# A change to a kernel

A Trainium2 kernel in raw Bass. Each change is traced through the code before it is run; then its result is given, and at the end why.

## The inputs

From the reference program:

~~~python
kernel_name = 'mk_metaformer_d1_conv_nchw1024_r4_c70659'
~~~

The reference program's inputs, by name, type and shape:

~~~text
x: float32 [8, 256, 32, 32]
L0_conv_in_proj_w: float32 [768, 256]
L0_conv_in_proj_b: float32 [768]
L0_conv_dw_w: float32 [256, 1, 3]
L0_conv_dw_b: float32 [256]
L0_conv_dbc_w: float32 [34, 256]
L0_conv_dbc_b: float32 [34]
L0_conv_A_log: float32 [2, 8]
L0_conv_Dparam: float32 [2]
L0_conv_mobius: float32 [2, 4]
L0_conv_out_proj_w: float32 [256, 256]
L0_conv_out_proj_b: float32 [256]
L0_ffn_gate_w: float32 [256, 8]
L0_ffn_gate_b: float32 [8]
L0_ffn_expert_w: float32 [8, 256, 256]
L0_ffn_expert_b: float32 [8, 256]
~~~

## The kernel

This version passes the check below. Parts that the changes do not touch are left out, as marked.

~~~python
from contextlib import ExitStack
import concourse.bass as bass
from concourse import mybir
F32 = mybir.dt.float32
F32R = mybir.dt.float32r
I32 = mybir.dt.int32
U32 = mybir.dt.uint32
ALU = mybir.AluOpType
ACT = mybir.ActivationFunctionType
AX = mybir.AxisListType
P = 128
SUB = 64
BIG = 1e30
GATE_MIN = 0.1
class Signal:
    def __init__(self, sem, per, start):
        self.sem, self.per, self.start = sem, per, start
    def at(self, unit, k):
        return unit * self.per + k + self.start
class Steps:
    def __init__(self, engine, counts, unit):
        self.engine, self.counts, self.unit, self.k = engine, counts, unit, 0
    def did(self, instruction):
        instruction.then_inc(self.counts.sem, 1)
        self.k += 1
    def settle(self):
        self.engine.wait_ge(self.counts.sem, self.counts.at(self.unit, self.k))
    def end(self):
        assert self.k == self.counts.per, (self.k, self.counts.per)
def metaformer(nc, x, in_w, in_b, dw_w, dw_b, dbc_w, dbc_b, a_log, d_par, mobius, out_w, out_b,
               gate_w, gate_b, exp_w, exp_b, out):
    NB, C, H, W = x.shape
    N = H * W
    HEADS, S = a_log.shape
    E = gate_w.shape[1]
    KC = C // P
    NT = N // P
    MI = in_w.shape[0] // P
    GB = 4
    NG = NB // GB
    ST = HEADS * GB
    R = 1 + 2 * S
    RW = P + R
    HALF = N // 2
    TPH = HALF // P
# ... lines 46 to 48 left out
    rows_d = nc.dram_tensor("rows_scratch", (NG * NT, ST, P, RW), F32).ap()
    y_d = nc.dram_tensor("y_scratch", (NG * NT, ST, P, P), F32).ap()
    rg_d = nc.dram_tensor("res_gate_scratch", (NB, P, 2 * KC * N), F32).ap()
    bc_d = nc.dram_tensor("bc_scratch", (2, S * ST, 6, P + SUB), F32).ap()
    with ExitStack() as ctx:
        def sb(name, shape, dt=F32):
            return ctx.enter_context(nc.sbuf_tensor(name, shape, dt))
        def sem(name):
            return ctx.enter_context(nc.semaphore(name))
        counted = []
        SMALL = 8
        def signal(name, per, start=1):
            counted.append(Signal(sem(name), per, start))
            return counted[-1]
# ... lines 63 to 66 left out
        wgate = [sb(f"wgate{v}", [P, KC, E], F32R) for v in "hl"]
# ... lines 68 to 76 left out
        gateb = sb("gateb", [P, E])
        expb = sb("expb", [E, C])
# ... lines 79 to 81 left out
        ident = sb("ident", [P, P])
# ... lines 83 to 85 left out
        before = sb("before", [P, P])
# ... lines 87 to 130 left out
        soft = [sb(f"soft{i}", [P, 3, TPH, E]) for i in range(2)]
        softs = sb("softs", [P, 3, TPH])
        wt = sb("wt", [E, HALF])
        bank = [ctx.enter_context(nc.psum_tensor(f"bank{i}", [P, 512], F32)) for i in range(8)]
        win_raw = xin[:, :, :].rearrange("p k n -> p (k n)")[:, 0:MI * C].rearrange("p (m c) -> p m c", c=C)
        wout_raw = xin[:, :, :].rearrange("p k n -> p (k n)")[:, MI * C:(MI + KC) * C].rearrange("p (m c) -> p m c", c=C)
        wexp_raw = ee[:, :, :].rearrange("p s n -> p (s n)").rearrange("p (j c) -> p j c", c=C)
# ... lines 138 to 143 left out
        ttm = [v.rearrange("p (t c) -> p t c", c=C)
               for v in (xf[:, 0, :], ysb[0][:, :, :].rearrange("p s n -> p (s n)"))]
        xn3 = xf[:, 1, :].rearrange("p (t c) -> p t c", c=C)
        zh, zl = (v[:, :, 0:HALF] for v in (xh, xl))
        rlf = rl[:, :, :].rearrange("p q n -> p (q n)")
        x3h, x3l = ((v[:, :, HALF:2 * HALF],
                     rlf[:, i * KC * HALF:(i + 1) * KC * HALF].rearrange("p (k n) -> p k n", k=KC))
                    for i, v in enumerate((xh, xl)))
        osb = stage[:, :, :].rearrange("p t c -> p (t c)")[:, 0:KC * HALF].rearrange("p (k n) -> p k n", k=KC)
# ... lines 153 to 211 left out
        gathered = [signal(f"gathered{i}", 16 * HEADS * TPH, start=16) for i in range(2)]
        idx3_ready = signal("idx3_ready", 1)
        idx3_step = signal("idx3_step", 3)
        t3_full = [signal(f"t3_full{i}", 3) for i in range(2)]
        t3_free = [signal(f"t3_free{i}", 2) for i in range(2)]
        m3_full = [signal(f"m3_full{i}", 3) for i in range(2)]
        m3_free = [signal(f"m3_free{i}", 3) for i in range(2)]
        r3_full = [signal(f"r3_full{i}", E // 2 + (i < KC)) for i in range(TPH)]
        r3_free = [signal(f"r3_free{i}", E // 2 + (i < KC)) for i in range(TPH)]
        y_gated = signal("y_gated", KC)
        z_ready = signal("z_ready", KC)
        zh_ready = signal("zh_ready", KC)
        zl_ready = signal("zl_ready", KC)
# ... lines 225 to 230 left out
        soft_exp = signal("soft_exp", 1)
        w3_ready = signal("w3_ready", 1)
        out_stored = signal("out_stored", 16)
        dve3 = signal("dve3", 2 * TPH + 1 + 8)
        dve3_ffn = signal("dve3_ffn", TPH * (E // 2))
        block = ctx.enter_context(nc.Block())
        CHUNKS = NG * NT
        A_BANK, B_BANK, SY_BANK = 4, 5, 6
        def bc(ap, axis, n):
            shape = list(ap.shape)
            shape.insert(axis, n)
            return ap.unsqueeze(axis).broadcast_to(shape)
        def part_waits(engine):
            engine.sem_inc(parted, 1)
        def split3(hi_lo_w, hi_lo_x):
            return ((hi_lo_w[0], hi_lo_x[0]), (hi_lo_w[0], hi_lo_x[1]), (hi_lo_w[1], hi_lo_x[0]))
        @block.sync
        def _(sync):
            sync.dma_start(win_raw, in_w.rearrange("(m p) c -> p m c", p=P)).then_inc(win_in, 16)
            sync.dma_start(wout_raw, out_w.rearrange("(m p) c -> p m c", p=P)).then_inc(win_in, 16)
            sync.dma_start(dbcraw[:, :], dbc_w).then_inc(win_in, 16)
            for dst, src in (
                (mob[:, :, :].rearrange("p h q -> p (h q)"), mobius.rearrange("h q -> (h q)").partition_broadcast(P)),
                (inb[:, :], in_b.rearrange("(m p) -> p m", p=P)),
                (dww[:, :, :], dw_w.rearrange("(k p) o t -> p k (o t)", p=P)),
                (dwb[:, :], dw_b.rearrange("(k p) -> p k", p=P)),
                (dbcb[:, :, :].rearrange("p h r -> p (h r)"), dbc_b.partition_broadcast(P)),
                (acol[:, :, :].rearrange("p h s -> p (h s)"), a_log.rearrange("h s -> (h s)").partition_broadcast(P)),
                (gateraw[:, :, :], gate_w.rearrange("(k p) e -> p k e", p=P)),
                (expb[:, :], exp_b),
            ):
                sync.dma_start(dst, src).then_inc(small_in, 16)
            sync.dma_start(wexp_raw, exp_w.rearrange("e (k p) d -> p (e k) d", p=P)).then_inc(wexp_in, 16)
            sync.wait_ge(weights_t, 6)
            with sync.Fori(0, NB) as b:
                sync.wait_ge(tb_full[1].sem, tb_full[1].at(b, 0))
                sync.dma_start(xin[:, :, :], x_v[b]).then_inc(xin_ready.sem, 16)
                sync.wait_ge(gate_ready.sem, gate_ready.at(b, 1))
                sync.dma_start(rg_d[b], rg[:, :, :].rearrange("p k n -> p (k n)")).then_inc(rg_stored.sem, 16)
            sync.wait_ge(scattered.sem, scattered.at(NB, 0))
            with sync.Fori(0, CHUNKS // 2) as u:
                for par in range(2):
                    q = 2 * u + par
                    sync.wait_ge(sy_free[1].sem, sy_free[1].at(q, 0))
                    sync.dma_start(xr[par][:, :, :], rows_d[q].rearrange("s r c -> r s c")).then_inc(
                        xr_ready[par].sem, 16)
                    sync.wait_ge(a_free.sem, a_free.at(q, 2))
                    sync.dma_start(bc_d[par], r6[:, :, :].bitcast(F32)).then_inc(bc_stored.sem, 16)
                    sync.wait_ge(bc_stored.sem, bc_stored.at(q, 16))
                    part_waits(sync)
                    sync.wait_ge(b_full.sem, b_full.at(q, 0))
                    for g in range(4):
                        sync.dma_start(rl[32 * g:32 * g + 6, :, :].bitcast(F32),
                                       bc_d[par, 16 * g:16 * g + 16].rearrange("q r c -> r q c")).then_inc(
                            rl_ready.sem, 16)
                    sync.wait_ge(sy_free[0].sem, sy_free[0].at(q, 2))
                    sync.wait_ge(sy_free[1].sem, sy_free[1].at(q, 2))
                    sync.dma_start(y_d[q].rearrange("s r c -> r s c"), ysb[par][:, :, :]).then_inc(
                        y_stored[par].sem, 16)
            sync.wait_ge(rg_stored.sem, rg_stored.at(NB, 0))
            sync.dma_start(rg[:, :, :].rearrange("p k n -> p (k n)"), rg_d[0]).then_inc(rg3_ready.sem, 16)
            sync.dma_start(xin[:, :, :], x_v[0]).then_inc(x3_ready.sem, 16)
            def batch3(b, ahead):
                if ahead:
                    sync.wait_ge(z_ready.sem, z_ready.at(2 * b + 2, 0))
                    sync.dma_start(rg[:, :, :].rearrange("p k n -> p (k n)"), rg_d[b + 1]).then_inc(
                        rg3_ready.sem, 16)
                    sync.wait_ge(t_ready.sem, t_ready.at(2 * b + 2, 0))
                    sync.dma_start(xin[:, :, :], x_v[b + 1]).then_inc(x3_ready.sem, 16)
                for hf in range(2):
                    for k in range(KC):
                        sync.wait_ge(r3_free[k].sem, r3_free[k].at(2 * b + hf, E // 2 + 1))
                    sync.dma_start(out_v[b, :, :, hf * HALF:(hf + 1) * HALF], osb).then_inc(out_stored.sem, 16)
            with sync.Fori(0, NB - 1) as b:
                batch3(b, True)
            batch3(NB - 1, False)
            sync.wait_ge(out_stored.sem, out_stored.at(2 * NB, 0))
        @block.gpsimd
        def _(pool):
            pool.dma_start(outb[:, :], out_b.rearrange("(k p) -> p k", p=P)).then_inc(scattered.sem, 16)
            pool.dma_start(gateb[:, :], gate_b.partition_broadcast(P)).then_inc(gathered[0].sem, 16)
            pool.dma_start(dpar[:, :], d_par.partition_broadcast(P)).then_inc(gathered[1].sem, 16)
            pool.memset(ident[:, :], 0.0).then_inc(pool_setup, 1)
            for m in (cumu, cuml, before):
                pool.memset(m[:, :], 1.0).then_inc(pool_setup, 1)
# ... lines 316 to 378 left out
            def gather(b, hf):
                pool.wait_ge(idx3_ready.sem, idx3_ready.at(b, 1))
                part_waits(pool)
                for t in range(hf * TPH, (hf + 1) * TPH):
                    for h in range(HEADS):
                        pool.indirect_dma_start(
                            out=xtm[:, t, h * P:(h + 1) * P], out_offset=None,
                            in_=y_d.rearrange("q s r c -> (q s r) c"),
                            in_offset=bass.IndirectOffsetOnAxis(ap=idxu[:, h, t:t + 1], axis=0)).then_inc(
                            gathered[hf].sem, 16)
            def front3(b, hf, ahead):
                v = 2 * b + hf
                cols = slice(hf * HALF, (hf + 1) * HALF)
                for k in range(KC):
                    pool.wait_ge(y_gated.sem, y_gated.at(v, k + 1))
                    pool.tensor_tensor(z[:, k, :], z[:, k, :], rg[:, k, cols], ALU.add).then_inc(z_ready.sem, 1)
                for k in range(KC):
                    pool.wait_ge(zh_ready.sem, zh_ready.at(v, k + 1))
                    pool.tensor_tensor(zl[:, k, :], z[:, k, :], zh[:, k, :].bitcast(F32),
                                       ALU.subtract).then_inc(zl_ready.sem, 1)
                if ahead:
                    gather(b + 1, hf)
            gather(0, 0)
# ... lines 402 to 410 left out
        def _(act):
# ... lines 412 to 416 left out
            act.wait_ge(wexp_in, 16)
            act.activation(wexp[0][:, :, :], wexp_raw, ACT.Copy).then_inc(act_setup, 1)
            act.wait_ge(det_ready, 1)
            act.activation(cx[:, 11, :, 0], cx[:, 10, :, 0], ACT.Sqrt).then_inc(act_setup, 1)
            act.wait_ge(pads_done, 2)
            with act.Fori(0, NB) as b:
                for f in range(4):
                    act.wait_ge(tb_full[f % 2].sem, tb_full[f % 2].at(b, f // 2 + 1))
                    act.activation(xtm[:, 2 * f:2 * f + 2, :].rearrange("p t c -> p (t c)"), bank[f % 2][:, :],
                                   ACT.Copy).then_inc(tb_free[f % 2].sem, 1)
                act.wait_ge(stats_done.sem, stats_done.at(b, 1))
                act.activation(std[:, :], mv[:, :, 1], ACT.Sqrt).then_inc(std_done.sem, 1)
# ... lines 429 to 455 left out
            with act.Fori(0, CHUNKS) as q:
# ... lines 457 to 462 left out
                for i in range(2):
# ... lines 464 to 466 left out
                    act.activation(r6[:, 3 * i:3 * i + 3:2, P:P + SUB],
                                   bc(bank[A_BANK][0:S * ST, P + o:P + o + SUB], 1, 2),
                                   ACT.Copy).then_inc(rows_hi.sem, 1)
                act.wait_ge(args_ready.sem, args_ready.at(q, 1))
                act.activation(args[:, :, :], args[:, :, :], ACT.Exp).then_inc(exp_args.sem, 1)
# ... lines 472 to 474 left out
                act.activation(cwt[:, :], bank[A_BANK][:, 0:P], ACT.Copy)
                act.activation(dec[:, :], bank[A_BANK][:, P:P + 1], ACT.Copy).then_inc(a_free.sem, 1)
                act.wait_ge(dist_ready.sem, dist_ready.at(q, 1))
                act.wait_ge(k_ready.sem, k_ready.at(q, 0))
# ... lines 479 to 484 left out
            def front3(v, par):
                for k in range(KC):
                    act.wait_ge(z_ready.sem, z_ready.at(v, k + 1))
                    act.activation(zh[:, k, :], z[:, k, :], ACT.Copy).then_inc(zh_ready.sem, 1)
                for m in range(KC):
                    act.wait_ge(m3_full[m].sem, m3_full[m].at(v, 1))
                    act.activation(tcm[:, m, :], bank[2 + m][:, :], ACT.Silu,
                                   bias=outb[:, m:m + 1]).then_inc(m3_free[m].sem, 1)
                for f in range(2):
                    act.wait_ge(t3_full[f].sem, t3_full[f].at(v, 2))
                    act.activation(ttm[par][:, 2 * f:2 * f + 2, :].rearrange("p t c -> p (t c)"), bank[f][:, :],
                                   ACT.Copy).then_inc(t3_free[f].sem, 1)
                act.wait_ge(stats3.sem, stats3.at(v, 1))
                act.activation(std[:, 0:TPH], mv[:, 0:TPH, 1], ACT.Sqrt).then_inc(std3.sem, 1)
                for k in range(KC):
                    act.wait_ge(t3_full[k].sem, t3_full[k].at(v, 3))
                    act.activation(x3h[par][:, k, :], bank[k][:, :], ACT.Copy).then_inc(x3h_ready.sem, 1)
                act.wait_ge(soft_in.sem, soft_in.at(v, 1))
                act.activation(soft[par][:, 1], soft[par][:, 0], ACT.Exp).then_inc(soft_exp.sem, 1)
            def step3(v, par, ahead):
                act.wait_ge(m3_full[1].sem, m3_full[1].at(v, 2))
                act.activation(wt[:, :], bank[3][0:E, :], ACT.Copy).then_inc(m3_free[1].sem, 1)
                if ahead:
                    front3(v + 1, 1 - par)
                act.wait_ge(out_stored.sem, out_stored.at(v, 0))
                for k in range(KC):
                    act.wait_ge(r3_full[k].sem, r3_full[k].at(v, E // 2 + 1))
                    act.activation(osb[:, k, :], bank[4 + k][:, :], ACT.Copy).then_inc(r3_free[k].sem, 1)
            front3(0, 0)
            with act.Fori(0, NB - 1) as b:
                step3(2 * b, 0, True)
# ... lines 516 to 519 left out
        def _(pe):
# ... lines 521 to 640 left out
            def transpose_tiles(dst, src):
                for i in range(TPH):
                    last = pe.transpose(dst[:, i * P:(i + 1) * P], src(i), ident[:, :])
                return last
            def y_by_channels(b, hf):
                pe.wait_ge(gathered[hf].sem, gathered[hf].at(b + 1, 0))
                for k in range(KC):
                    pe.wait_ge(t3_free[k].sem, t3_free[k].at(2 * b + hf, 0))
                    transpose_tiles(bank[k], lambda i: xtm[:, TPH * hf + i, k * P:(k + 1) * P]).then_inc(
                        t3_full[k].sem, 1)
            def out_proj(v):
                pe.wait_ge(zl_ready.sem, zl_ready.at(v, KC))
                for m in range(KC):
                    pe.wait_ge(m3_free[m].sem, m3_free[m].at(v, 0))
                    for n, (w, x_) in enumerate(split3(wout, (zh, zl))):
                        for k in range(KC):
                            last = pe.matmul(bank[2 + m][:, :], w[:, k, m * P:(m + 1) * P], x_[:, k, :],
                                             start=(n + k == 0), stop=(n + k == 3))
                    last.then_inc(m3_full[m].sem, 1)
            def t_by_tokens(v):
                pe.wait_ge(t_ready.sem, t_ready.at(v, KC))
                for f in range(2):
                    pe.wait_ge(y_gated.sem, y_gated.at(v, f + 1))
                    for i in range(2):
                        t = 2 * f + i
                        for k in range(KC):
                            last = pe.transpose(bank[f][:, (KC * i + k) * P:(KC * i + k + 1) * P],
                                                tcm[:, k, t * P:(t + 1) * P], ident[:, :])
                    last.then_inc(t3_full[f].sem, 1)
            def normalised_by_channels(v):
                pe.wait_ge(xn3_ready.sem, xn3_ready.at(v, TPH))
                for k in range(KC):
                    pe.wait_ge(t3_free[k].sem, t3_free[k].at(v, 1))
                    transpose_tiles(bank[k], lambda i: xn3[:, i, k * P:(k + 1) * P]).then_inc(t3_full[k].sem, 1)
            def logits(v, par):
                for k in range(KC):
                    pe.wait_ge(t3_free[k].sem, t3_free[k].at(v, 2))
                pe.wait_ge(m3_free[0].sem, m3_free[0].at(v, 1))
                for i in range(TPH):
                    for n, (w, x_) in enumerate(split3(wgate, (x3h[par], x3l[par]))):
                        for k in range(KC):
                            last = pe.matmul(bank[2][:, i * E:(i + 1) * E], x_[:, k, i * P:(i + 1) * P],
                                             w[:, k, :], start=(n + k == 0), stop=(n + k == 3))
                last.then_inc(m3_full[0].sem, 1)
            def weights_by_experts(v, par):
                pe.wait_ge(w3_ready.sem, w3_ready.at(v, 1))
                pe.wait_ge(m3_free[1].sem, m3_free[1].at(v, 1))
                transpose_tiles(bank[3][0:E, :], lambda i: soft[par][:, 2, i, :]).then_inc(m3_full[1].sem, 1)
            def weighted_biases(v):
                pe.wait_ge(m3_free[0].sem, m3_free[0].at(v, 2))
                pe.wait_ge(m3_free[1].sem, m3_free[1].at(v, 2))
                for f in range(2):
                    for i in range(2):
                        t = 2 * f + i
                        last = pe.matmul(bank[2 + f][:, i * C:(i + 1) * C], wt[:, t * P:(t + 1) * P], expb[:, :],
                                         start=True, stop=True)
                    last.then_inc(m3_full[f].sem, 1)
            def experts(v, par, lo, hi):
                for n8 in range(lo, hi):
                    ep, i = divmod(n8, TPH)
                    pe.wait_ge(r3_free[i].sem, r3_free[i].at(v, ep))
                    for n, (w, x_) in enumerate(split3(wexp, (x3h[par], x3l[par]))):
                        for k in range(KC):
                            last = pe.matmul(bank[4 + i][:, :], x_[:, k, i * P:(i + 1) * P],
                                             w[:, 2 * ep * KC + k:2 * ep * KC + k + KC + 1:KC, :],
                                             start=(n + k == 0), stop=(n + k == 3))
                    last.then_inc(r3_full[i].sem, 1)
            def result_by_channels(v, par):
                for k in range(KC):
                    for i in range(TPH):
                        pe.wait_ge(r3_free[i].sem, r3_free[i].at(v, E // 2))
                    transpose_tiles(bank[4 + k], lambda i: ttm[par][:, i, k * P:(k + 1) * P]).then_inc(
                        r3_full[k].sem, 1)
            def step3(b, hf, ahead):
                v, par = 2 * b + hf, hf
                nb, nhf = (b, 1) if hf == 0 else (b + 1, 0)
                if ahead:
                    y_by_channels(nb, nhf)
                experts(v, par, 0, 1)
                weights_by_experts(v, par)
                experts(v, par, 1, 3)
                weighted_biases(v)
                experts(v, par, 3, 4)
                if ahead:
                    out_proj(v + 1)
                experts(v, par, 4, 7)
                if ahead:
                    t_by_tokens(v + 1)
                experts(v, par, 7, 11)
                if ahead:
                    normalised_by_channels(v + 1)
                experts(v, par, 11, 13)
                if ahead:
                    logits(v + 1, 1 - par)
                experts(v, par, 13, 16)
                result_by_channels(v, par)
            y_by_channels(0, 0)
            out_proj(0)
            t_by_tokens(0)
            normalised_by_channels(0)
            logits(0, 0)
            with pe.Fori(0, NB - 1) as b:
                step3(b, 0, True)
                step3(b, 1, True)
            step3(NB - 1, 0, True)
            step3(NB - 1, 1, False)
        @block.vector
        def _(dve):
            own = Steps(dve, dve_setup, 0)
            def tt(out, a, b, op):
                own.did(dve.tensor_tensor(out, a, b, op))
                own.settle()
            def ts(out, a, s1, s2, op0, op1=ALU.bypass):
                own.did(dve.tensor_scalar(out, a, s1, s2, op0, op1))
                own.settle()
# ... lines 756 to 808 left out
            def coef(i):
                return bc(mob[:, :, i], 2, NT)
# ... lines 811 to 1015 left out
            def next_rows(b):
                dve.wait_ge(idx3_ready.sem, idx3_ready.at(b, 1))
                dve.tensor_scalar(batch_no[:, :], batch_no[:, :], 1.0, None, ALU.add).then_inc(idx3_step.sem, 1)
                dve.wait_ge(idx3_step.sem, idx3_step.at(b, 1))
                dve.tensor_scalar(jump[:, :], batch_no[:, :], float(GB), float(NT * ST * P - GB * P), ALU.is_equal,
                                  ALU.mult).then_inc(idx3_step.sem, 1)
                dve.wait_ge(idx3_step.sem, idx3_step.at(b, 2))
                dve.tensor_scalar(idxf[:, :, :], idxf[:, :, :], jump[:, :], float(P), ALU.add, ALU.add).then_inc(
                    idx3_step.sem, 1)
                dve.wait_ge(idx3_step.sem, idx3_step.at(b, 3))
                for hf in range(2):
                    dve.wait_ge(gathered[hf].sem, gathered[hf].at(b + 1, 0))
                dve.tensor_copy(idxu[:, :, :], idxf[:, :, :]).then_inc(idx3_ready.sem, 1)
            def gate_y(b, hf):
                v = 2 * b + hf
                dve.wait_ge(rg3_ready.sem, rg3_ready.at(b, 16))
                dve.wait_ge(zl_ready.sem, zl_ready.at(v, 0))
                for k in range(KC):
                    dve.wait_ge(t3_full[k].sem, t3_full[k].at(v, 1))
                    dve.tensor_tensor(z[:, k, :], bank[k][:, :], rg[:, KC + k, hf * HALF:(hf + 1) * HALF],
                                      ALU.mult).then_inc(y_gated.sem, 1)
            def residual(b, hf):
                v = 2 * b + hf
                dve.wait_ge(x3_ready.sem, x3_ready.at(b, 16))
                for k in range(KC):
                    dve.wait_ge(m3_free[k].sem, m3_free[k].at(v, 1))
                    dve.tensor_tensor(tcm[:, k, :], tcm[:, k, :], xin[:, k, hf * HALF:(hf + 1) * HALF],
                                      ALU.add).then_inc(t_ready.sem, 1)
            def normalise(own, v, par):
                for i in range(TPH):
                    dve.wait_ge(t3_free[i // 2].sem, t3_free[i // 2].at(v, 1))
                    own.did(dve.bn_stats(bst[:, i, :], ttm[par][:, i, :]))
                own.settle()
                part_waits(dve)
                for i in range(TPH):
                    own.did(dve.bn_aggr(mv[:, i, :], bst[:, i, :]))
                own.settle()
                dve.tensor_scalar(mv[:, 0:TPH, 1], mv[:, 0:TPH, 1], eps_t, None, ALU.add).then_inc(stats3.sem, 1)
                dve.wait_ge(std3.sem, std3.at(v, 1))
                own.did(dve.reciprocal(rstd[:, 0:TPH], std[:, 0:TPH]))
                own.settle()
                for i in range(TPH):
                    dve.tensor_scalar(xn3[:, i, :], ttm[par][:, i, :], mv[:, i, 0:1], rstd[:, i:i + 1],
                                      ALU.subtract, ALU.mult).then_inc(xn3_ready.sem, 1)
            def low_part(v, par):
                for k in range(KC):
                    dve.wait_ge(x3h_ready.sem, x3h_ready.at(v, k + 1))
                    dve.tensor_tensor(x3l[par][:, k, :], bank[k][:, :], x3h[par][:, k, :].bitcast(F32),
                                      ALU.subtract).then_inc(t3_free[k].sem, 1)
            def softmax_in(own, v, par):
                sf = soft[par]
                dve.wait_ge(m3_full[0].sem, m3_full[0].at(v, 2))
                dve.tensor_tensor(sf[:, 0], bank[2][:, 0:TPH * E].rearrange("p (t e) -> p t e", e=E),
                                  bc(gateb[:, :], 1, TPH), ALU.add).then_inc(m3_free[0].sem, 1)
                dve.wait_ge(m3_free[0].sem, m3_free[0].at(v, 2))
                own.did(dve.tensor_reduce(softs[:, 0, :], sf[:, 0], AX.X, ALU.max))
                own.settle()
                dve.tensor_tensor(sf[:, 0], sf[:, 0], bc(softs[:, 0, :], 2, E), ALU.subtract).then_inc(
                    soft_in.sem, 1)
            def softmax_out(own, v, par):
                sf = soft[par]
                dve.wait_ge(soft_exp.sem, soft_exp.at(v, 1))
                own.did(dve.tensor_reduce(softs[:, 0, :], sf[:, 1], AX.X, ALU.add))
                own.settle()
                own.did(dve.reciprocal(softs[:, 1, :], softs[:, 0, :]))
                own.settle()
                own.did(dve.tensor_tensor(sf[:, 1], sf[:, 1], bc(softs[:, 1, :], 2, E), ALU.mult))
                own.settle()
                own.did(dve.scalar_tensor_tensor(sf[:, 1], sf[:, 1], GATE_MIN, sf[:, 1], ALU.is_ge, ALU.mult))
                own.settle()
                own.did(dve.tensor_reduce(softs[:, 0, :], sf[:, 1], AX.X, ALU.add))
                own.settle()
                own.did(dve.scalar_tensor_tensor(softs[:, 0, :], softs[:, 0, :], 0.0, softs[:, 0, :],
                                                 ALU.is_equal, ALU.add))
                own.settle()
                own.did(dve.reciprocal(softs[:, 1, :], softs[:, 0, :]))
                own.settle()
                dve.tensor_tensor(sf[:, 2], sf[:, 1], bc(softs[:, 1, :], 2, E), ALU.mult).then_inc(w3_ready.sem, 1)
            def add_biases(v, par):
                for i in range(TPH):
                    dve.wait_ge(r3_free[i].sem, r3_free[i].at(v, 1))
                for f in range(2):
                    tiles = ttm[par][:, 2 * f:2 * f + 2, :].rearrange("p t c -> p (t c)")
                    dve.wait_ge(m3_full[f].sem, m3_full[f].at(v, 3))
                    dve.tensor_tensor(tiles, tiles, bank[2 + f][:, :], ALU.add).then_inc(m3_free[f].sem, 1)
            def add_experts(v, par, pair):
                units = [divmod(n8, TPH) for n8 in (2 * pair, 2 * pair + 1)]
                for ep, i in units:
                    dve.wait_ge(r3_full[i].sem, r3_full[i].at(v, ep + 1))
                    if ep:
                        dve.wait_ge(r3_free[i].sem, r3_free[i].at(v, ep))
                    if ep == 1 and i % 2 == 0:
                        dve.wait_ge(m3_free[i // 2].sem, m3_free[i // 2].at(v, 3))
                    dve.scalar_tensor_tensor(ttm[par][:, i, :], bank[4 + i][:, 0:C],
                                             soft[par][:, 2, i, 2 * ep:2 * ep + 1], ttm[par][:, i, :],
                                             ALU.mult, ALU.add).then_inc(dve3_ffn.sem, 1)
                for n, (ep, i) in enumerate(units):
                    dve.wait_ge(dve3_ffn.sem, dve3_ffn.at(v, 2 * pair + n + 1))
                    dve.scalar_tensor_tensor(ttm[par][:, i, :], bank[4 + i][:, C:2 * C],
                                             soft[par][:, 2, i, 2 * ep + 1:2 * ep + 2], ttm[par][:, i, :],
                                             ALU.mult, ALU.add).then_inc(r3_free[i].sem, 1)
            def step3(b, hf, ahead, rows_ahead):
                v, par = 2 * b + hf, hf
                nb, nhf = (b, 1) if hf == 0 else (b + 1, 0)
                own = Steps(dve, dve3, v + 1)
                dve.wait_ge(w3_ready.sem, w3_ready.at(v, 1))
                add_experts(v, par, 0)
                if ahead:
                    gate_y(nb, nhf)
                add_experts(v, par, 1)
                add_biases(v, par)
                if rows_ahead:
                    next_rows(nb)
                add_experts(v, par, 2)
                if ahead:
                    residual(nb, nhf)
                add_experts(v, par, 3)
                if ahead:
                    normalise(own, v + 1, 1 - par)
                add_experts(v, par, 4)
                add_experts(v, par, 5)
                if ahead:
                    low_part(v + 1, 1 - par)
                add_experts(v, par, 6)
                if ahead:
                    softmax_in(own, v + 1, 1 - par)
                add_experts(v, par, 7)
                if ahead:
                    softmax_out(own, v + 1, 1 - par)
                    own.end()
            own = Steps(dve, dve3, 0)
            gate_y(0, 0)
            next_rows(0)
            residual(0, 0)
            normalise(own, 0, 0)
            low_part(0, 0)
            softmax_in(own, 0, 0)
            softmax_out(own, 0, 0)
            own.end()
            with dve.Fori(0, NB - 1) as b:
                step3(b, 0, True, False)
# ... lines 1157 to 1159 left out
_INS = ['x', 'L0_conv_in_proj_w', 'L0_conv_in_proj_b', 'L0_conv_dw_w', 'L0_conv_dw_b', 'L0_conv_dbc_w',
        'L0_conv_dbc_b', 'L0_conv_A_log', 'L0_conv_Dparam', 'L0_conv_mobius', 'L0_conv_out_proj_w',
        'L0_conv_out_proj_b', 'L0_ffn_gate_w', 'L0_ffn_gate_b', 'L0_ffn_expert_w', 'L0_ffn_expert_b']
def kernel(**inputs):
# ... lines 1164 to 1169 left out
    for name in _INS:
        a = _np.ascontiguousarray(inputs[name])
        arrays[f"in_{name}"] = a
        args.append(nc.dram_tensor(f"in_{name}", a.shape, _mybir.dt.from_np(a.dtype), kind="ExternalInput").ap())
    out = nc.dram_tensor("out_0", inputs["x"].shape, _mybir.dt.float32, kind="ExternalOutput").ap()
# ... lines 1175 to 1178 left out
~~~

## The check

Each version is built for the chip and then run in the instruction-level simulator with its race detector on. The run must end, and the outputs must be finite and agree with the reference within bounds. A version can fail by a data race, a semaphore race, a deadlock, NaN or inf, wrong values, a read of memory that it has not written, or a refusal by the build. The simulator fills memory that was never written with NaN and refuses most reads of bytes that still belong to an earlier tile. The race detector takes semaphore waits and drains, with what follows from them, as order. Queue order serves between TensorE's matmuls and transposes, except in the row-tile case below; on another engine it does not order a compute instruction's write after an earlier compute instruction's read, whatever the distance. It also counts as data races, when nothing orders them, two engines on one PSUM bank and 32-partition quadrant, reads included; two matmuls from different row tiles of one tiling mode into one bank and quadrant; and two Pool instructions in which different Q7 cores both read or both write the same 16 partitions, the cores being counted from each operand's start partition. A wait on an engine's compute instruction covers its earlier compute instructions. Most reads of SBUF or PSUM bytes last written under another tensor's name are refused, padding included.

## Change 1, to the kernel above

~~~diff
--- before.py
+++ after.py
@@ -131,6 +131,7 @@
         soft = [sb(f"soft{i}", [P, 3, TPH, E]) for i in range(2)]
         softs = sb("softs", [P, 3, TPH])
         wt = sb("wt", [E, HALF])
+        lgt = sb("lgt", [E, HALF])
         bank = [ctx.enter_context(nc.psum_tensor(f"bank{i}", [P, 512], F32)) for i in range(8)]
         win_raw = xin[:, :, :].rearrange("p k n -> p (k n)")[:, 0:MI * C].rearrange("p (m c) -> p m c", c=C)
         wout_raw = xin[:, :, :].rearrange("p k n -> p (k n)")[:, MI * C:(MI + KC) * C].rearrange("p (m c) -> p m c", c=C)
@@ -212,12 +213,21 @@
         gathered = [signal(f"gathered{i}", 16 * HEADS * TPH, start=16) for i in range(2)]
         idx3_ready = signal("idx3_ready", 1)
         idx3_step = signal("idx3_step", 3)
-        t3_full = [signal(f"t3_full{i}", 3) for i in range(2)]
-        t3_free = [signal(f"t3_free{i}", 2) for i in range(2)]
-        m3_full = [signal(f"m3_full{i}", 3) for i in range(2)]
-        m3_free = [signal(f"m3_free{i}", 3) for i in range(2)]
-        r3_full = [signal(f"r3_full{i}", E // 2 + (i < KC)) for i in range(TPH)]
-        r3_free = [signal(f"r3_free{i}", E // 2 + (i < KC)) for i in range(TPH)]
+        res_full = [signal(f"res_full{i}", 1) for i in range(2)]
+        res_free = [signal(f"res_free{i}", 1) for i in range(2)]
+        y_full = [signal(f"y_full{i}", 1) for i in range(2)]
+        wt_full = signal("wt_full", 1)
+        wt_ready = signal("wt_ready", 1)
+        bias_full = [signal(f"bias_full{i}", 1) for i in range(2)]
+        bias_added = [signal(f"bias_added{i}", 1) for i in range(2)]
+        t_full = [signal(f"t_full{i}", 1) for i in range(2)]
+        t_copied = [signal(f"t_copied{i}", 1) for i in range(2)]
+        xn_full = [signal(f"xn_full{i}", 1) for i in range(2)]
+        x3l_ready = [signal(f"x3l_ready{i}", 1) for i in range(2)]
+        m3_full = [signal(f"m3_full{i}", 2) for i in range(2)]
+        m3_free = [signal(f"m3_free{i}", 2) for i in range(2)]
+        r3_full = [signal(f"r3_full{i}", E // 2) for i in range(TPH)]
+        r3_free = [signal(f"r3_free{i}", E // 2) for i in range(TPH)]
         y_gated = signal("y_gated", KC)
         z_ready = signal("z_ready", KC)
         zh_ready = signal("zh_ready", KC)
@@ -231,7 +241,8 @@
         soft_exp = signal("soft_exp", 1)
         w3_ready = signal("w3_ready", 1)
         out_stored = signal("out_stored", 16)
-        dve3 = signal("dve3", 2 * TPH + 1 + 8)
+        dve3_soft = signal("dve3_soft", 7)
+        dve3 = signal("dve3", 2 * TPH + 2)
         dve3_ffn = signal("dve3_ffn", TPH * (E // 2))
         block = ctx.enter_context(nc.Block())
         CHUNKS = NG * NT
@@ -299,7 +310,7 @@
                     sync.dma_start(xin[:, :, :], x_v[b + 1]).then_inc(x3_ready.sem, 16)
                 for hf in range(2):
                     for k in range(KC):
-                        sync.wait_ge(r3_free[k].sem, r3_free[k].at(2 * b + hf, E // 2 + 1))
+                        sync.wait_ge(res_free[k].sem, res_free[k].at(2 * b + hf, 1))
                     sync.dma_start(out_v[b, :, :, hf * HALF:(hf + 1) * HALF], osb).then_inc(out_stored.sem, 16)
             with sync.Fori(0, NB - 1) as b:
                 batch3(b, True)
@@ -392,10 +403,6 @@
                 for k in range(KC):
                     pool.wait_ge(y_gated.sem, y_gated.at(v, k + 1))
                     pool.tensor_tensor(z[:, k, :], z[:, k, :], rg[:, k, cols], ALU.add).then_inc(z_ready.sem, 1)
-                for k in range(KC):
-                    pool.wait_ge(zh_ready.sem, zh_ready.at(v, k + 1))
-                    pool.tensor_tensor(zl[:, k, :], z[:, k, :], zh[:, k, :].bitcast(F32),
-                                       ALU.subtract).then_inc(zl_ready.sem, 1)
                 if ahead:
                     gather(b + 1, hf)
             gather(0, 0)
@@ -491,25 +498,27 @@
                     act.activation(tcm[:, m, :], bank[2 + m][:, :], ACT.Silu,
                                    bias=outb[:, m:m + 1]).then_inc(m3_free[m].sem, 1)
                 for f in range(2):
-                    act.wait_ge(t3_full[f].sem, t3_full[f].at(v, 2))
+                    act.wait_ge(t_full[f].sem, t_full[f].at(v, 1))
                     act.activation(ttm[par][:, 2 * f:2 * f + 2, :].rearrange("p t c -> p (t c)"), bank[f][:, :],
-                                   ACT.Copy).then_inc(t3_free[f].sem, 1)
+                                   ACT.Copy).then_inc(t_copied[f].sem, 1)
                 act.wait_ge(stats3.sem, stats3.at(v, 1))
                 act.activation(std[:, 0:TPH], mv[:, 0:TPH, 1], ACT.Sqrt).then_inc(std3.sem, 1)
                 for k in range(KC):
-                    act.wait_ge(t3_full[k].sem, t3_full[k].at(v, 3))
+                    act.wait_ge(xn_full[k].sem, xn_full[k].at(v, 1))
                     act.activation(x3h[par][:, k, :], bank[k][:, :], ACT.Copy).then_inc(x3h_ready.sem, 1)
+                act.wait_ge(m3_full[0].sem, m3_full[0].at(v, 2))
+                act.activation(lgt[:, :], bank[2][0:E, :], ACT.Copy).then_inc(m3_free[0].sem, 1)
                 act.wait_ge(soft_in.sem, soft_in.at(v, 1))
                 act.activation(soft[par][:, 1], soft[par][:, 0], ACT.Exp).then_inc(soft_exp.sem, 1)
             def step3(v, par, ahead):
-                act.wait_ge(m3_full[1].sem, m3_full[1].at(v, 2))
-                act.activation(wt[:, :], bank[3][0:E, :], ACT.Copy).then_inc(m3_free[1].sem, 1)
+                act.wait_ge(wt_full.sem, wt_full.at(v, 1))
+                act.activation(wt[:, :], bank[1][0:E, :], ACT.Copy).then_inc(wt_ready.sem, 1)
                 if ahead:
                     front3(v + 1, 1 - par)
                 act.wait_ge(out_stored.sem, out_stored.at(v, 0))
                 for k in range(KC):
-                    act.wait_ge(r3_full[k].sem, r3_full[k].at(v, E // 2 + 1))
-                    act.activation(osb[:, k, :], bank[4 + k][:, :], ACT.Copy).then_inc(r3_free[k].sem, 1)
+                    act.wait_ge(res_full[k].sem, res_full[k].at(v, 1))
+                    act.activation(osb[:, k, :], bank[k][:, :], ACT.Copy).then_inc(res_free[k].sem, 1)
             front3(0, 0)
             with act.Fori(0, NB - 1) as b:
                 step3(2 * b, 0, True)
@@ -642,12 +651,13 @@
                 for i in range(TPH):
                     last = pe.transpose(dst[:, i * P:(i + 1) * P], src(i), ident[:, :])
                 return last
-            def y_by_channels(b, hf):
+            def y_by_channels(b, hf, result_before=False):
                 pe.wait_ge(gathered[hf].sem, gathered[hf].at(b + 1, 0))
                 for k in range(KC):
-                    pe.wait_ge(t3_free[k].sem, t3_free[k].at(2 * b + hf, 0))
+                    if result_before:
+                        pe.wait_ge(res_free[k].sem, res_free[k].at(2 * b + hf - 1, 0))
                     transpose_tiles(bank[k], lambda i: xtm[:, TPH * hf + i, k * P:(k + 1) * P]).then_inc(
-                        t3_full[k].sem, 1)
+                        y_full[k].sem, 1)
             def out_proj(v):
                 pe.wait_ge(zl_ready.sem, zl_ready.at(v, KC))
                 for m in range(KC):
@@ -661,40 +671,47 @@
                 pe.wait_ge(t_ready.sem, t_ready.at(v, KC))
                 for f in range(2):
                     pe.wait_ge(y_gated.sem, y_gated.at(v, f + 1))
+                    pe.wait_ge(bias_added[f].sem, bias_added[f].at(v, 0))
                     for i in range(2):
                         t = 2 * f + i
                         for k in range(KC):
                             last = pe.transpose(bank[f][:, (KC * i + k) * P:(KC * i + k + 1) * P],
                                                 tcm[:, k, t * P:(t + 1) * P], ident[:, :])
-                    last.then_inc(t3_full[f].sem, 1)
+                    last.then_inc(t_full[f].sem, 1)
             def normalised_by_channels(v):
                 pe.wait_ge(xn3_ready.sem, xn3_ready.at(v, TPH))
                 for k in range(KC):
-                    pe.wait_ge(t3_free[k].sem, t3_free[k].at(v, 1))
-                    transpose_tiles(bank[k], lambda i: xn3[:, i, k * P:(k + 1) * P]).then_inc(t3_full[k].sem, 1)
+                    pe.wait_ge(t_copied[k].sem, t_copied[k].at(v, 1))
+                    transpose_tiles(bank[k], lambda i: xn3[:, i, k * P:(k + 1) * P]).then_inc(xn_full[k].sem, 1)
             def logits(v, par):
                 for k in range(KC):
-                    pe.wait_ge(t3_free[k].sem, t3_free[k].at(v, 2))
+                    pe.wait_ge(x3l_ready[k].sem, x3l_ready[k].at(v, 1))
                 pe.wait_ge(m3_free[0].sem, m3_free[0].at(v, 1))
+                for n, (w, x_) in enumerate(split3(wgate, (x3h[par], x3l[par]))):
+                    for k in range(KC):
+                        last = pe.matmul(bank[2][0:E, :], w[:, k, :], x_[:, k, :], start=(n + k == 0),
+                                         stop=(n + k == 3))
+                last.then_inc(m3_full[0].sem, 1)
+            def logits_by_tokens(v):
+                pe.wait_ge(m3_free[0].sem, m3_free[0].at(v, 2))
+                pe.wait_ge(m3_free[1].sem, m3_free[1].at(v, 1))
                 for i in range(TPH):
-                    for n, (w, x_) in enumerate(split3(wgate, (x3h[par], x3l[par]))):
-                        for k in range(KC):
-                            last = pe.matmul(bank[2][:, i * E:(i + 1) * E], x_[:, k, i * P:(i + 1) * P],
-                                             w[:, k, :], start=(n + k == 0), stop=(n + k == 3))
-                last.then_inc(m3_full[0].sem, 1)
-            def weights_by_experts(v, par):
+                    last = pe.transpose(bank[3][:, i * E:(i + 1) * E], lgt[:, i * P:(i + 1) * P], ident[0:E, 0:E])
+                last.then_inc(m3_full[1].sem, 1)
+            def weights_by_experts(v, par, ahead):
                 pe.wait_ge(w3_ready.sem, w3_ready.at(v, 1))
-                pe.wait_ge(m3_free[1].sem, m3_free[1].at(v, 1))
-                transpose_tiles(bank[3][0:E, :], lambda i: soft[par][:, 2, i, :]).then_inc(m3_full[1].sem, 1)
+                pe.wait_ge(x3l_ready[1].sem, x3l_ready[1].at(v, 1))
+                if ahead:
+                    pe.wait_ge(y_gated.sem, y_gated.at(v + 1, KC))
+                transpose_tiles(bank[1][0:E, :], lambda i: soft[par][:, 2, i, :]).then_inc(wt_full.sem, 1)
             def weighted_biases(v):
-                pe.wait_ge(m3_free[0].sem, m3_free[0].at(v, 2))
-                pe.wait_ge(m3_free[1].sem, m3_free[1].at(v, 2))
+                pe.wait_ge(wt_ready.sem, wt_ready.at(v, 1))
                 for f in range(2):
                     for i in range(2):
                         t = 2 * f + i
-                        last = pe.matmul(bank[2 + f][:, i * C:(i + 1) * C], wt[:, t * P:(t + 1) * P], expb[:, :],
+                        last = pe.matmul(bank[f][:, i * C:(i + 1) * C], wt[:, t * P:(t + 1) * P], expb[:, :],
                                          start=True, stop=True)
-                    last.then_inc(m3_full[f].sem, 1)
+                    last.then_inc(bias_full[f].sem, 1)
             def experts(v, par, lo, hi):
                 for n8 in range(lo, hi):
                     ep, i = divmod(n8, TPH)
@@ -705,45 +722,53 @@
                                              w[:, 2 * ep * KC + k:2 * ep * KC + k + KC + 1:KC, :],
                                              start=(n + k == 0), stop=(n + k == 3))
                     last.then_inc(r3_full[i].sem, 1)
-            def result_by_channels(v, par):
-                for k in range(KC):
-                    for i in range(TPH):
-                        pe.wait_ge(r3_free[i].sem, r3_free[i].at(v, E // 2))
-                    transpose_tiles(bank[4 + k], lambda i: ttm[par][:, i, k * P:(k + 1) * P]).then_inc(
-                        r3_full[k].sem, 1)
-            def step3(b, hf, ahead):
+            def result_by_channels(v, par, ahead):
+                for i in range(TPH):
+                    pe.wait_ge(r3_free[i].sem, r3_free[i].at(v, E // 2))
+                for k in range(KC):
+                    if ahead:
+                        pe.wait_ge(x3l_ready[k].sem, x3l_ready[k].at(v + 1, 1))
+                    transpose_tiles(bank[k], lambda i: ttm[par][:, i, k * P:(k + 1) * P]).then_inc(
+                        res_full[k].sem, 1)
+            def step3(b, hf, ahead, y_ahead):
                 v, par = 2 * b + hf, hf
-                nb, nhf = (b, 1) if hf == 0 else (b + 1, 0)
-                if ahead:
-                    y_by_channels(nb, nhf)
-                experts(v, par, 0, 1)
-                weights_by_experts(v, par)
-                experts(v, par, 1, 3)
+                nxt = 1 - par
+                experts(v, par, 2, 4)
+                weights_by_experts(v, par, ahead)
+                experts(v, par, 4, 5)
                 weighted_biases(v)
-                experts(v, par, 3, 4)
+                experts(v, par, 5, 6)
                 if ahead:
                     out_proj(v + 1)
-                experts(v, par, 4, 7)
+                experts(v, par, 6, 9)
                 if ahead:
                     t_by_tokens(v + 1)
-                experts(v, par, 7, 11)
+                experts(v, par, 9, 14)
                 if ahead:
                     normalised_by_channels(v + 1)
-                experts(v, par, 11, 13)
-                if ahead:
-                    logits(v + 1, 1 - par)
-                experts(v, par, 13, 16)
-                result_by_channels(v, par)
+                experts(v, par, 14, 16)
+                if ahead:
+                    logits(v + 1, nxt)
+                    experts(v + 1, nxt, 0, 1)
+                    logits_by_tokens(v + 1)
+                    experts(v + 1, nxt, 1, 2)
+                result_by_channels(v, par, ahead)
+                if y_ahead:
+                    y_by_channels(b + 1, hf, True)
             y_by_channels(0, 0)
             out_proj(0)
             t_by_tokens(0)
             normalised_by_channels(0)
             logits(0, 0)
+            experts(0, 0, 0, 1)
+            logits_by_tokens(0)
+            experts(0, 0, 1, 2)
+            y_by_channels(0, 1)
             with pe.Fori(0, NB - 1) as b:
-                step3(b, 0, True)
-                step3(b, 1, True)
-            step3(NB - 1, 0, True)
-            step3(NB - 1, 1, False)
+                step3(b, 0, True, True)
+                step3(b, 1, True, True)
+            step3(NB - 1, 0, True, False)
+            step3(NB - 1, 1, False, False)
         @block.vector
         def _(dve):
             own = Steps(dve, dve_setup, 0)
@@ -1031,9 +1056,14 @@
                 dve.wait_ge(rg3_ready.sem, rg3_ready.at(b, 16))
                 dve.wait_ge(zl_ready.sem, zl_ready.at(v, 0))
                 for k in range(KC):
-                    dve.wait_ge(t3_full[k].sem, t3_full[k].at(v, 1))
+                    dve.wait_ge(y_full[k].sem, y_full[k].at(v, 1))
                     dve.tensor_tensor(z[:, k, :], bank[k][:, :], rg[:, KC + k, hf * HALF:(hf + 1) * HALF],
                                       ALU.mult).then_inc(y_gated.sem, 1)
+            def low_z(v):
+                for k in range(KC):
+                    dve.wait_ge(zh_ready.sem, zh_ready.at(v, k + 1))
+                    dve.tensor_tensor(zl[:, k, :], z[:, k, :], zh[:, k, :].bitcast(F32),
+                                      ALU.subtract).then_inc(zl_ready.sem, 1)
             def residual(b, hf):
                 v = 2 * b + hf
                 dve.wait_ge(x3_ready.sem, x3_ready.at(b, 16))
@@ -1043,7 +1073,7 @@
                                       ALU.add).then_inc(t_ready.sem, 1)
             def normalise(own, v, par):
                 for i in range(TPH):
-                    dve.wait_ge(t3_free[i // 2].sem, t3_free[i // 2].at(v, 1))
+                    dve.wait_ge(t_copied[i // 2].sem, t_copied[i // 2].at(v, 1))
                     own.did(dve.bn_stats(bst[:, i, :], ttm[par][:, i, :]))
                 own.settle()
                 part_waits(dve)
@@ -1061,13 +1091,13 @@
                 for k in range(KC):
                     dve.wait_ge(x3h_ready.sem, x3h_ready.at(v, k + 1))
                     dve.tensor_tensor(x3l[par][:, k, :], bank[k][:, :], x3h[par][:, k, :].bitcast(F32),
-                                      ALU.subtract).then_inc(t3_free[k].sem, 1)
+                                      ALU.subtract).then_inc(x3l_ready[k].sem, 1)
             def softmax_in(own, v, par):
                 sf = soft[par]
-                dve.wait_ge(m3_full[0].sem, m3_full[0].at(v, 2))
-                dve.tensor_tensor(sf[:, 0], bank[2][:, 0:TPH * E].rearrange("p (t e) -> p t e", e=E),
-                                  bc(gateb[:, :], 1, TPH), ALU.add).then_inc(m3_free[0].sem, 1)
-                dve.wait_ge(m3_free[0].sem, m3_free[0].at(v, 2))
+                dve.wait_ge(m3_full[1].sem, m3_full[1].at(v, 2))
+                dve.tensor_tensor(sf[:, 0], bank[3][:, 0:TPH * E].rearrange("p (t e) -> p t e", e=E),
+                                  bc(gateb[:, :], 1, TPH), ALU.add).then_inc(m3_free[1].sem, 1)
+                dve.wait_ge(m3_free[1].sem, m3_free[1].at(v, 2))
                 own.did(dve.tensor_reduce(softs[:, 0, :], sf[:, 0], AX.X, ALU.max))
                 own.settle()
                 dve.tensor_tensor(sf[:, 0], sf[:, 0], bc(softs[:, 0, :], 2, E), ALU.subtract).then_inc(
@@ -1093,19 +1123,19 @@
                 dve.tensor_tensor(sf[:, 2], sf[:, 1], bc(softs[:, 1, :], 2, E), ALU.mult).then_inc(w3_ready.sem, 1)
             def add_biases(v, par):
                 for i in range(TPH):
-                    dve.wait_ge(r3_free[i].sem, r3_free[i].at(v, 1))
+                    dve.wait_ge(r3_free[i].sem, r3_free[i].at(v, 1 + (i < 2)))
                 for f in range(2):
                     tiles = ttm[par][:, 2 * f:2 * f + 2, :].rearrange("p t c -> p (t c)")
-                    dve.wait_ge(m3_full[f].sem, m3_full[f].at(v, 3))
-                    dve.tensor_tensor(tiles, tiles, bank[2 + f][:, :], ALU.add).then_inc(m3_free[f].sem, 1)
+                    dve.wait_ge(bias_full[f].sem, bias_full[f].at(v, 1))
+                    dve.tensor_tensor(tiles, tiles, bank[f][:, :], ALU.add).then_inc(bias_added[f].sem, 1)
             def add_experts(v, par, pair):
                 units = [divmod(n8, TPH) for n8 in (2 * pair, 2 * pair + 1)]
                 for ep, i in units:
                     dve.wait_ge(r3_full[i].sem, r3_full[i].at(v, ep + 1))
                     if ep:
                         dve.wait_ge(r3_free[i].sem, r3_free[i].at(v, ep))
-                    if ep == 1 and i % 2 == 0:
-                        dve.wait_ge(m3_free[i // 2].sem, m3_free[i // 2].at(v, 3))
+                    if pair in (3, 4) and i % 2 == 0:
+                        dve.wait_ge(bias_added[i // 2].sem, bias_added[i // 2].at(v, 1))
                     dve.scalar_tensor_tensor(ttm[par][:, i, :], bank[4 + i][:, 0:C],
                                              soft[par][:, 2, i, 2 * ep:2 * ep + 1], ttm[par][:, i, :],
                                              ALU.mult, ALU.add).then_inc(dve3_ffn.sem, 1)
@@ -1117,40 +1147,41 @@
             def step3(b, hf, ahead, rows_ahead):
                 v, par = 2 * b + hf, hf
                 nb, nhf = (b, 1) if hf == 0 else (b + 1, 0)
+                softmax_out(Steps(dve, dve3_soft, v), v, par)
+                dve.wait_ge(w3_ready.sem, w3_ready.at(v, 1))
                 own = Steps(dve, dve3, v + 1)
-                dve.wait_ge(w3_ready.sem, w3_ready.at(v, 1))
+                if ahead:
+                    gate_y(nb, nhf)
                 add_experts(v, par, 0)
-                if ahead:
-                    gate_y(nb, nhf)
                 add_experts(v, par, 1)
-                add_biases(v, par)
+                if ahead:
+                    low_z(v + 1)
                 if rows_ahead:
                     next_rows(nb)
                 add_experts(v, par, 2)
+                add_biases(v, par)
+                add_experts(v, par, 3)
                 if ahead:
                     residual(nb, nhf)
-                add_experts(v, par, 3)
+                add_experts(v, par, 4)
                 if ahead:
                     normalise(own, v + 1, 1 - par)
-                add_experts(v, par, 4)
                 add_experts(v, par, 5)
+                add_experts(v, par, 6)
                 if ahead:
                     low_part(v + 1, 1 - par)
-                add_experts(v, par, 6)
+                add_experts(v, par, 7)
                 if ahead:
                     softmax_in(own, v + 1, 1 - par)
-                add_experts(v, par, 7)
-                if ahead:
-                    softmax_out(own, v + 1, 1 - par)
                     own.end()
             own = Steps(dve, dve3, 0)
             gate_y(0, 0)
+            low_z(0)
             next_rows(0)
             residual(0, 0)
             normalise(own, 0, 0)
             low_part(0, 0)
             softmax_in(own, 0, 0)
-            softmax_out(own, 0, 0)
             own.end()
             with dve.Fori(0, NB - 1) as b:
                 step3(b, 0, True, False)
~~~

### Trace

1. Hunks in order.
 - `lgt [E, HALF]` is added in SBUF.
 - The signals `t3_*` become `y_full`, `t_full`, `t_copied`, `xn_full` and `x3l_ready`. `res_*`, `wt_*`, `bias_*` and `dve3_soft` (7) are added; `m3_*` is 2 per unit, `r3_*` is E//2, and `dve3` is 2·TPH+2.
 - Sync: the output store waits on `res_free`.
 - Pool: the `zl` subtraction leaves `front3`.
 - ACT: it copies logits into `lgt`, weights from bank 1, and results from banks 0/1 instead of 4/5.
 - PE: y for unit v+2 is transposed at the end of step v. Logits are computed expert-major in bank 2 and transposed into bank 3. Weights go to bank 1, biases to banks 0/1 and the result to banks 0/1. Two expert units of v+1 run ahead.
 - DVE: `low_z` is added, `softmax_out` opens the step, and `add_biases` comes later.

2. Sizes. C=256, KC=2, NT=8, TPH=4 and HALF=512; `experts` runs 16 units, so E=8. `lgt` takes 2 KiB per partition, a small growth. Fifteen semaphores are added net; the total cannot be formed from the printed lines.

3. Step counts. `normalise` does 4 `bn_stats`, 4 `bn_aggr` and 1 reciprocal; with the single `did` in `softmax_in` that is 10 = 2·4+2. `softmax_out` does reduce, reciprocal, mult, threshold, reduce, is_equal add and reciprocal, which is 7. Both match their declarations.

4. Per-unit counts. `m3_full[0]` gets `out_proj` and `logits`; `m3_full[1]` gets `out_proj` and `logits_by_tokens`. `m3_free[0]` gets the `tcm` and `lgt` copies; `m3_free[1]` gets the `tcm` copy and the `softmax_in` add. Each is 2. `r3_full` and `r3_free` get one per `ep`, four in all. The initial increments of `counted` are in lines left out.

5. Does moving `zl` to DVE lose an order? `low_z(v+1)` waits for `zh_ready` of v+1. That ACT instruction follows ACT's wait for `m3_full[m].at(v, 1)`, so PE's `out_proj(v)` has finished reading `zl`. `gate_y` overwrites `z` only after `zl_ready.at(v, 0)`, which covers ACT's and DVE's reads. This one closes.

6. New buffer `lgt`: ACT writes 8 partitions × 512 columns before `m3_free[0]` reaches `at(v, 2)`, and `logits_by_tokens` waits for exactly that. Its next overwrite follows `m3_full[0].at(v+1, 2)`, a PE instruction later than those transposes. `ident[0:E, 0:E]` fits the 8-partition source. The bank 3 write also waits for `m3_free[1].at(v, 1)`.

7. Could PE and DVE wait in a circle in a middle step? PE experts 6–8 need pairs 1 and 2 freed, ahead of `residual`. `t_by_tokens` needs `residual` (after pair 3) and the biases. Experts 9–13 need frees through pair 4, which precedes `normalise`. `normalised_by_channels` follows expert 13; `low_part` follows pair 6 (experts 12, 13). Experts 14 and 15 need pair 5. Units 0 and 1 of v+1 need pair 6. No cycle appears. Sync loads `rg` for b+1 after z of 2b+1, produced in step 2b, so `gate_y(2b+2)` is fed in time.

8. `ttm` against the biases. `add_biases` waits for `r3_free[i].at(v, 1 + (i < 2))`: pairs 0, 1 and 2 are complete. Pair 3 waits for `bias_added[1]` at i=2, pair 4 for `bias_added[0]` at i=0. The order is complete.

9. Banks 0/1 in the first step, v=0. The prologue's y(1) is written after `logits(0, 0)` has waited for both `x3l_ready` signals. `gate_y(0, 1)` reads it. `weights_by_experts(0, 0, True)` waits for `y_gated.at(1, KC)` before overwriting bank 1. This holds.

10. Banks 0/1 in a middle step v. `result_by_channels(v-1)` writes them at the end of step v-1, and ACT reads them with `act.activation(osb[:, k, :], bank[k][:, :], ...)`, incrementing `res_free`. Then y(v+1) waits for `res_free[k].at(v, 0)`, which means the copies of results 0 to v-1 are done. `weights_by_experts(v)` comes later still. The protection against overwriting a result therefore comes from `y_by_channels` with `result_before=True`.

11. Does that protection exist on the last trip? `step3(NB - 1, 0, True, False)` has unit 2NB-2. It writes result(2NB-2) into banks 0 and 1 and skips y because `y_ahead` is False. PE then enters `step3(NB - 1, 1, False, False)`, unit V=2NB-1, with no PE wait on `res_free` in between.

12. What precedes the next write to bank 1? `experts(V, 1, 2, 4)` waits for `r3_free[2]` and `r3_free[3]` at (V, 0), which are DVE's pair 7 of V-1. `weights_by_experts(V, 1, False)` waits for `w3_ready.at(V, 1)` and `x3l_ready[1].at(V, 1)`; the `y_gated` wait is skipped. It then transposes four times into `bank[1][0:E, :]`, columns 0 to 511.

13. Could `w3_ready(V)` carry the ACT copy? It follows `soft_exp(V)`, the last instruction of ACT's `front3(V)`. ACT's `step3(V-1)` runs `front3(V)` first, then waits for `out_stored`, then for `res_full[k]`, and only then copies bank 0 and bank 1. The copies are later than `soft_exp(V)`, so the signal says nothing of them. `x3l_ready(V)` comes from an ACT point earlier still.

14. Does another route close it? `wt_ready(V)` comes after the copies in ACT's order, but only `weighted_biases` waits for it, after the bank 1 write. It protects bank 0 only. Sync's wait on `res_free` for this copy never reaches PE. PE's write to bank 1, partitions 0–7, and ACT's read of all 128 partitions are thus unordered. The Trainium skill's PSUM page says that a TensorE write and a ScalarE read on one bank × quadrant must be kept apart by a semaphore. Here both the bank conflict and the overwrite of an uncopied result are open.

15. Remaining places. `wt` is overwritten after `wt_full`, which follows the earlier bias matmuls. `ttm[par]` is rewritten by ACT after `t_full(v+2)`, a PE instruction later than result(v). `softs` is reused after a wait on `w3_ready`. x3h/x3l of a parity are rewritten after `xn_full`, later than that parity's old experts. No further fault appears.

16. Weighing. Counts, the cycle check and the new buffer hold. The one open edge is in the last unit: bank 1 is written by `weights_by_experts` without any wait covering ACT's `osb` copy of the previous result. It is absent on every schedule, so the race detector should report it. Wrong values could follow but rank behind it. The forecast is a data race.

Verdict before the run: it fails with a data race (chance of passing: 5 in 100).

### Result

The version failed with a data race.

~~~text
PsumBankConflict: PSUM bank conflict (core 0): PE WRITE(bank1) and the earlier Activation READ(bank1) both use PSUM bank 1, partitions 0-31, and nothing orders them: the earlier instruction is Activation instruction #880 and engine PE is only synchronized with Activation instructions through #878.
Prior Instruction I-1057 : ACT Activation wait:S[res_full1]>=16 out=[dt.float32@stage_set+512:[[2320, 128], [1, 512]]] in=[dt.float32@bank1_set:[[512, 128], [1, 512]], 0, 1, 0] func=ActivationFunctionType.Copy  update:S[res_free1]++1
Current Instruction I-2430 :  PE Matmult wait:S[x3l_ready1]>=17 out=[dt.float32@bank1_set:[[512, 8], [1, 128]]] in=[dt.float32@ident_set:[[128, 128], [1, 128]], dt.float32@soft1_set+64:[[96, 128], [1, 8]]] start_tensor_calc=True stop_tensor_calc=True is_transpose=True tile_size=(128, 32) tile_position=(0, 0) 
~~~

## Trying a fix

Steps 11 to 14 found this. With NB = 8, `res_full1>=16` is `res_full[1].at(14, 1)`, the result copy of unit 14; `x3l_ready1>=17` is `x3l_ready[1].at(15, 1)` in `weights_by_experts(15, 1, False)`. PE knows ACT through #878; the copy is #880.

~~~diff
--- before.py
+++ after.py
@@ -704,4 +704,6 @@
                 if ahead:
                     pe.wait_ge(y_gated.sem, y_gated.at(v + 1, KC))
+                else:
+                    pe.wait_ge(res_free[1].sem, res_free[1].at(v, 0))
                 transpose_tiles(bank[1][0:E, :], lambda i: soft[par][:, 2, i, :]).then_inc(wt_full.sem, 1)
             def weighted_biases(v):
~~~

`res_free[1].at(15, 0)` is 16, reached by the bank 1 copy of unit 14; ACT copies bank 0 before it, so both banks are covered. That copy needs `res_full` of unit 14, already issued by PE, and stores through unit 13, so no circle forms. No increment or space is added. The run had reached the last unit, so only its tail could hide a second fault, or the final comparison a wrong value. Chance of passing: 90 in 100.

The patched version passed the check.

The pass confirms that the added wait removes the reported conflict in the simulator and that no second fault lay behind it there; the patched version was not run on a chip. The patch cures the fault. It gives up only the freedom of PE to begin the last unit's weight transposes, and what PE issues behind them, before ACT has copied the previous result out of bank 1.

## Why change 1 failed

The deciding rule, in the message and on the Trainium skill's PSUM page: a TensorE write and a ScalarE read on one bank and 32-partition quadrant must be ordered.

Before the change the results went to banks 4 and 5, and ACT's copies counted in `r3_free[0]` and `r3_free[1]`. `experts` waited for those counts before the next unit wrote the banks, in the last unit too.

A chip would be harmed if the two overlap: the page gives a collision error and wrong reads, and an early transpose overwrites partitions 0–7 of the result (not run).

The trace in hindsight. Steps 11 to 14 decided it: the skipped y call, then the proof that neither `w3_ready` nor `x3l_ready` carries the copy.

Step 2 is false in "Fifteen semaphores are added net". The `res_*`, `y_full`, `wt_*`, `bias_*`, `t_full`, `t_copied`, `xn_full` and `x3l_ready` signals make 20, `dve3_soft` makes 21, and four `t3_*` go, so the net is 17.

The build gave a program, so space and semaphore number were no obstacle. The patched version's pass supports the closings of steps 5 to 8 in the simulator. Step 4's initial increments rested on left-out lines; the thresholds in the message fit a start of 1.

To carry over. When a change reuses PSUM banks and places the wait for their reader inside a call made only under a flag such as `y_ahead`, trace the trips that skip the call and find which wait then covers that reader before the next write.
